# A change to a kernel

A Trainium2 kernel in raw Bass. Each change is traced through the code before it is run; then its result is given, and at the end why.

## The inputs

From the reference program:

~~~python
kernel_name = 'mk_gnn_resnorm_d2_gnn_r8_fd6dff'
_drawn_inputs = setup_inputs
def setup_inputs(seed: int=0):
    np.random.seed(seed)
    _w = jnp.asarray
    def _rec_inputs():
        import jax
        import jax.numpy as jnp
        _gk = jax.random.key(seed)
        x = -0.0009044 + 1 * jax.random.normal(jax.random.fold_in(_gk, 1), (12500, 16), jnp.float32)
        src = jax.random.randint(jax.random.fold_in(_gk, 2), (400000,), 0, 12500, jnp.int32)
        dst = jax.random.randint(jax.random.fold_in(_gk, 3), (400000,), 0, 12500, jnp.int32)
        _o = jnp.argsort(dst, stable=True)
        src = src[_o]
        dst = dst[_o]
        edge_attr_16 = 0.000189758 + 1.00013 * jax.random.normal(jax.random.fold_in(_gk, 11), (400000, 16), jnp.float32)
        edge_attr_2 = jax.random.uniform(jax.random.fold_in(_gk, 12), (400000, 2), jnp.float32, 0.0, 1)
        return (x, src, dst, edge_attr_16, edge_attr_2)
    x, src, dst, edge_attr_16, edge_attr_2 = _rec_inputs()
    def _L0_gnn_setup():
        import jax, jax.numpy as jnp
        import numpy as np
        N_NODES = 12500
        N_EDGES = 400000
        N_CH = 16
        DT_MIN, DT_MAX = (0.01, 2.0)
        EPS = 1e-06
        key = jax.random.key(seed)
        k1, k2, k3 = jax.random.split(key, 3)
        u = jax.random.normal(k1, (N_NODES, N_CH), dtype=jnp.float32)
        edge_index = jax.random.randint(k2, (2, N_EDGES), 0, N_NODES, dtype=jnp.int64)
        edge_attr = jax.random.uniform(k3, (N_EDGES, 2), dtype=jnp.float32)
        dt = jnp.full((1,), 0.2, dtype=jnp.float32)
        g = jnp.full((1,), 9.81, dtype=jnp.float32)
        return {'u': u, 'edge_index': edge_index, 'edge_attr': edge_attr, 'dt': dt, 'g': g}
    _L0_gnn_all = _L0_gnn_setup()
    _L0_gnn_in = {k: v for k, v in _L0_gnn_all.items() if k in ('dt', 'g')}
    del _L0_gnn_all
    def _L1_gnn_setup():
        import jax, jax.numpy as jnp
        import numpy as np
        N_NODES = 12500
        N_EDGES = 400000
        D_FEAT = 16
        key = jax.random.key(seed)
        k1, k2, k3 = jax.random.split(key, 3)
        x = jax.random.normal(k1, (N_NODES, D_FEAT), dtype=jnp.float32)
        edge_index = jax.random.randint(k2, (2, N_EDGES), 0, N_NODES, dtype=jnp.int64)
        edge_attr = jax.random.normal(k3, (N_EDGES, D_FEAT), dtype=jnp.float32)
        return {'x': x, 'edge_index': edge_index, 'edge_attr': edge_attr}
    _L1_gnn_all = _L1_gnn_setup()
    _L1_gnn_in = {k: v for k, v in _L1_gnn_all.items() if k in ()}
    del _L1_gnn_all
    return {'x': x, 'src': src, 'dst': dst, 'edge_attr_16': edge_attr_16, 'edge_attr_2': edge_attr_2, 'L0_gnn_dt': _L0_gnn_in['dt'], 'L0_gnn_g': _L0_gnn_in['g']}
def setup_inputs(seed=0):
    import zlib
    import numpy as np
    out = dict(_drawn_inputs(seed))
    spreads = {}
    factors = {}
    for name, (base, spread) in spreads.items():
        noise = np.random.default_rng([zlib.crc32(name.encode()), seed]).standard_normal(out[name].shape)
        drawn = base * np.exp(spread * noise) if base else spread * noise
        out[name] = jnp.asarray(drawn.astype(out[name].dtype))
    for name, factor in factors.items():
        out[name] = (out[name] * factor).astype(out[name].dtype)
    return out
~~~

## The kernel

This version passes the check below. Parts that the changes do not touch are left out, as marked.

~~~python
import concourse.bass as bass
from concourse import mybir
from contextlib import ExitStack
def gnn_kernel(nc, x, src, dst, edge_attr_16, edge_attr_2, dt_in, g_in, out):
    f32, bf16, f16, i32 = mybir.dt.float32, mybir.dt.bfloat16, mybir.dt.float16, mybir.dt.int32
    ALU = mybir.AluOpType
    ACT = mybir.ActivationFunctionType
    AX = mybir.AxisListType.X
    ds = bass.ds
    P = 128
    NODES, F = x.shape
    EDGES = src.shape[0]
    J = 25
    CH = P * J
    C = EDGES // CH
    assert C * CH == EDGES and C % 2 == 1 and C <= P and C >= 7
    LO = P // F
    HI = -(-NODES // LO)
    HB = -(-HI // 32) * 8
    HCOL = 4 * HB
    WIN = 112
    SPL = 3
    HLV = 2
    V = 2 * F + 2
    ONE = V - 1
    PADN = NODES + 140
    XR = 125
    XC = NODES // XR
    HT = -(-HI // P)
    FULLH = NODES // LO // P
    SIXTEENS = XR // 16 * 16
    RING, LEAD = 13, 12
    assert XR == C
    assert NODES <= 1 << 14 and WIN == 16 * 7
    EPS = 1e-5
    xparts_d = nc.dram_tensor("xparts_d", [PADN, SPL * F], bf16, kind="Internal").ap()
    rel_d = nc.dram_tensor("rel_d", [C, CH], f16, kind="Internal").ap()
# ... lines 38 to 42 left out
    with ctx:
        def sb(name, shape, dt):
            return ctx.enter_context(nc.sbuf_tensor(name, shape, dt))
        def pb(name, shape, dt):
            return ctx.enter_context(nc.psum_tensor(name, shape, dt))
        def sem(name):
            return ctx.enter_context(nc.semaphore(name))
        src_i = sb("src_i", [P, 2, J], i32)
        dst_i = sb("dst_i", [P, 2, J], i32)
        a2 = sb("a2", [P, 2, J * 2], f32)
        a16 = sb("a16", [P, 2, J * F], f32)
        x_src = sb("x_src", [P, 2, J * F], f32)
        xwin = sb("xwin", [P, SPL * F], bf16)
# ... lines 56 to 65 left out
        lo_i = sb("lo_i", [P, J], i32)
        hi_i = sb("hi_i", [P, J], i32)
        hi_f = sb("hi_f", [P, 2, J], f32)
        lo_hot = sb("lo_hot", [P, J, LO], f16)
        SPREAD = J * HLV * LO * F
        spread_lo = sb("spread_lo", [P, SPREAD + J * LO * F], f16)
        lo_rows = spread_lo[:, SPREAD:].rearrange("p (j l f) -> p j l f", l=LO, f=F)
        dx = sb("dx", [P, J], f32)
        w = sb("w", [P, J], f32)
        x_dst = sb("x_dst", [P, J, F], f32)
        x_dst_more = sb("x_dst_more", [P, J, F], f32)
        left = sb("left", [P, J, ONE], f32)
        pay = sb("pay", [P, J, F + 1], f32)
        parts = sb("parts", [P, J, SPL, V], bf16)
        halves = sb("halves", [P, J, HLV, F], f16)
        spread = spread_lo[:, 0:SPREAD].rearrange("p (j k l f) -> p j k l f", j=J, k=HLV, l=LO)
        fin_mem = sb("fin_mem", [P, HT * LO * V + 5 * HT * LO], f32)
        top = sb("top", [P, J], f32)
        scale = sb("scale", [P, 2, J], f32)
        unscale = sb("unscale", [P, J], f32)
        scaled = sb("scaled", [P, J, F], f32)
        hi_hot = sb("hi_hot", [P, RING, HCOL], bf16)
        dst_sum = sb("dst_sum", [P, PADN], f32)
        col_h = sb("col_h", [P, HCOL], f16)
        col_i = sb("col_i", [P, P], i32)
        col_f = sb("col_f", [P, P], f32)
        row_i = sb("row_i", [P, 1], i32)
        row_f = sb("row_f", [P, 1], f32)
        row_neg = sb("row_neg", [P, 1], f32)
        ident = sb("ident", [P, P], f32)
        ident_b = sb("ident_b", [P, P], bf16)
        x_fin = sb("x_fin", [P, HT, P], f32)
        before = sb("before", [P, P], f32)
# ... lines 99 to 104 left out
        base_all = sb("base_all", [P, P], f32)
        base_tab = sb("base_tab", [1, P], i32)
        more_tab = sb("more_tab", [1, P], i32)
        stage_tab = sb("stage_tab", [1, (C + 1) * 4], i32)
        gdt = sb("gdt", [P, 4], f32)
        ps_src = pb("ps_src", [P, 4, 512], f32)
        ps_x = pb("ps_x", [P, 3, 512], f32)
        ps_w = pb("ps_w", [P, 512], f32)
        PER = 10
        TPB = 512 * 4 // (P * 2)
        turned = ps_x[:, :, :].rearrange("p q n -> p (q n)").bitcast(bf16).rearrange("p (j e) -> p j e", e=P)
        turned_last = ps_w[:, 0:P // 2].bitcast(bf16)
        further_node = fin_mem[:, :].bitcast(bf16)[:, 0:J * P].rearrange("p (j e) -> p j e", e=P)
        x_rows = dst_sum[0:XR, 0:XC * F]
        x_rest = dst_sum[0:XR, XC * F:2 * XC * F].rearrange("p (n f) -> p n f", f=F)
        CLEAR = (2 * XC * F, 2 * XC * F + CH)
        dst_all = dst_sum[0:C, CLEAR[0]:CLEAR[1]].bitcast(i32)
        x_split = spread[:, :, :, :, :].rearrange("p j k l f -> p (j k l f)").bitcast(bf16)[0:XR, 0:XC * SPL * F] \
            .rearrange("p (n k f) -> p n k f", k=SPL, f=F)
# ... lines 124 to 137 left out
        dve_step = sem("dve_step")
# ... lines 139 to 149 left out
        dst_rel_ready = sem("dst_rel_ready")
# ... lines 151 to 156 left out
        slope_ready = sem("slope_ready")
        attr0_ready = sem("attr0_ready")
        attr_left_ready = sem("attr_left_ready")
        attr1_ready = sem("attr1_ready")
        pay_ready = sem("pay_ready")
        lo_ready = sem("lo_ready")
        lo_rows_ready = sem("lo_rows_ready")
        part0_ready = sem("part0_ready")
        left_ready = sem("left_ready")
        part1_ready = sem("part1_ready")
        parts_ready = sem("parts_ready")
        scaled_ready = sem("scaled_ready")
# ... lines 169 to 171 left out
        win_added = sem("win_added")
# ... lines 173 to 200 left out
        PAIRS = (C - 3) // 2
        def bc(ap, axis, n):
            u = ap.unsqueeze(axis)
            shape = list(u.shape)
            shape[axis] = n
            return u.to_broadcast(shape)
        def later(base, g, first):
            return nc.s_assert_within(base + (g - first + 1) * WIN, 0, NODES - 1,
                                      skip_runtime_bounds_check_because="windows are counted up to the one that holds the greatest dst")
        def further_span(eng, c):
            return nc.values_load_multi_w_load_instructions(more_tab[0:1, ds(c, 2)], engines=[eng.engine], min_val=0, max_val=C * (NODES // WIN))[1]
        def further_in(eng, span, body):
            first, last = span
            with eng.If(last > first):
                with eng.Fori(first, last) as g:
                    body(g, first)
        HALF = LO // 2
        turned_src = ps_src[:, :, :].rearrange("p q (h m) -> p (q h) m", m=P)
        def fin_bank(h, half):
            return [ps_x[:, 0, :], ps_x[:, 1, :], ps_x[:, 2, :], ps_w][h % 2 * 2 + half]
        big = fin_mem
        NF = HT * P
# ... lines 223 to 229 left out
        stat = big[:, HT * LO * V:HT * LO * V + 5 * HT * LO]
        H2 = HT // 2
        def stats(q, i=None):
            lo, hi = {None: (0, HT), 0: (0, H2), 1: (H2, HT)}[i]
            return stat[:, q * HT * LO + lo * LO:q * HT * LO + hi * LO]
        assert H2 <= 8 and HT - H2 <= 8
        TURN_AT, PART_AT = 3, 7
        TAIL = NODES * F - FULLH * P * P
        TROW, TCOL = TAIL // P, TAIL % P
        SUM_AT, ROWS_AT = 11, 0
        FIVES = J // 5
        EARLY = 3
        LATE_AT = {2: 1, 3: 1, 8: 2}
        PIECES = {2: ["x_of_dst"], 3: ["x_in", "rel2"], 4: ["dst_hot"], 5: ["diff"], 6: ["attr_left", "dst_hot"], 7: ["pay", "lo"],
                  8: ["dst_hot"], 9: ["scale", "dst_hot"], 10: ["scaled", "attr_parts"], 11: ["left", "dst_hot"], 12: ["parts"], 14: ["dst_rel"],
                  15: ["spread"], 16: ["spread"], 18: ["spread"], 19: ["spread"], 22: ["spread"], 23: ["spread"], 24: ["slope"]}
        FIRST_PIECES = {0: ["dst_rel", "slope"]}
        SECOND_PIECES = {0: ["attr_left", "rel2"] + ["dst_hot"] * 5 + ["attr_parts", "dst_rel", "x_of_dst", "x_in", "lo", "diff", "pay", "scale", "scaled", "left", "parts",
                            "slope"] + ["spread"] * 6}
        FIRST_HALF = ["dst_rel", "slope"]
        A_STEPS, B_STEPS, W_STEPS = 2, 19, 1
        NSTEP = A_STEPS + B_STEPS + W_STEPS
        HOTS_FREE, HOTS_READY = 5, 2
        def slot(j):
            return j % RING
        @block.sync
        def _(sp):
            def load_src(c, b):
                sp.dma_start(src_i[:, b, :], src_v[ds(c, 1), :, :].rearrange("o p j -> (o p) j")).then_inc(src_loaded[b], 16)
            def load_dst(c, b):
                sp.dma_start(dst_i[:, b, :], dst_v[ds(c, 1), :, :].rearrange("o p j -> (o p) j")).then_inc(dst_loaded[b], 16)
            def load_a2(c, b):
                sp.dma_start(a2[:, b, :], a2_v[ds(c, 1), :, :].rearrange("o p j -> (o p) j")).then_inc(a2_loaded[b], 16)
            def load_a16(c, b):
                sp.dma_start(a16[:, b, :], a16_v[ds(c, 1), :, :].rearrange("o p j -> (o p) j")).then_inc(a16_loaded[b], 16)
            def load_rel(c):
                sp.dma_start(rel_all[:, :, :].rearrange("p j e -> p (j e)"), rel_d[ds(c, 1), :].to_broadcast([P, CH])).then_inc(rel_loaded, 16)
            def load_window(c):
                base = sp.value_load(base_tab[0:1, ds(c, 1)], min_val=0, max_val=NODES - 1)
                sp.dma_start(xwin[0:WIN, :], xparts_d[ds(base, WIN), :]).then_inc(win_loaded, 16)
# ... lines 270 to 288 left out
            def reload_src(n, b):
                sp.wait_ge(pay_ready if isinstance(n, int) and n == 0 else lo_ready, n + 1)
                load_src(n + 2, b)
            def reload_edges(m, b):
                sp.wait_ge(dst_rel_ready, m + 1)
                load_dst(m + 2, b)
                sp.wait_ge(x_dst_ready, m + 1)
                load_window(m + 1)
                sp.wait_ge(node_diff_ready, m + 2)
                sp.sem_inc(rel_begun, 1)
                load_rel(m + 2)
                sp.wait_ge(slope_ready, m + 1)
                load_a2(m + 2, b)
                sp.wait_ge(attr_left_ready, m + 1)
                load_a16(m + 2, b)
# ... lines 304 to 336 left out
        def _(pool):
# ... lines 338 to 354 left out
            AHEAD, GROUP = 10, 5
# ... lines 356 to 362 left out
            nc.gpsimd.tensor_tensor(attr.rearrange("p h (l f) -> p (h l) f", f=F),
                                    sum_f.rearrange("p h l v -> p (h l) v")[:, :, F + 1:2 * F + 1],
                                    bc(stat[:, 2 * HT * LO:3 * HT * LO], 2, F), ALU.mult).then_inc(attr_ready, 1)
        @block.scalar
        def _(act):
# ... lines 368 to 372 left out
            act.wait_ge(x_loaded, 32)
            nc.scalar.copy(x_split[:, :, 0, :], x_rows.rearrange("p (n f) -> p n f", f=F)).then_inc(xpart0_ready, 1)
            act.wait_ge(xrest_ready, 1)
            nc.scalar.copy(x_split[:, :, 1, :], x_rest).then_inc(xpart1_ready, 1)
            act.wait_ge(zeros_ready, 1)
            act.dma_start(xparts_d[NODES:NODES + P, :], zeros[:, 0:SPL * F]).then_inc(xparts_stored, 16)
# ... lines 379 to 381 left out
            act.dma_start(xparts_rows[SIXTEENS:XR, :], split_rows[SIXTEENS:XR, :]).then_inc(xparts_stored, 16)
            nc.scalar.copy(dst_sum[:, 0:CLEAR[0]], zeros[:, 0:1].to_broadcast([P, CLEAR[0]])).then_inc(sums_clear, 1)
            nc.scalar.copy(dst_sum[:, CLEAR[1]:PADN], zeros[:, 0:1].to_broadcast([P, PADN - CLEAR[1]])).then_inc(sums_clear, 1)
            act.wait_ge(dst_max_ready, 1)
            nc.scalar.copy(dst_sum[:, CLEAR[0]:CLEAR[1]], zeros[:, 0:1].to_broadcast([P, CH])).then_inc(sums_clear, 1)
            def take_turned():
                for q in range(3):
                    nc.scalar.copy(further_node[0:WIN, q * TPB:(q + 1) * TPB, :], turned[0:WIN, q * TPB:(q + 1) * TPB, :])
                return nc.scalar.copy(further_node[0:WIN, J - 1, :], turned_last[0:WIN, :])
            def further_rows(n):
                base = act.value_load(base_tab[0:1, ds(n, 1)], min_val=0, max_val=NODES - 1)
                span = further_span(act, n)
                def more(g, first):
                    act.wait_ge(more_x, g + 1)
                    act.dma_start(xwin_more[0:WIN, :], xparts_d[ds(later(base, g, first), WIN), :]).then_inc(more_loaded, 16)
                    act.wait_ge(more_turned, g + 1)
                    take_turned().then_inc(more_evac, 1)
                further_in(act, span, more)
            def finish(n, k, b, first=False):
                further_rows(n)
                if not first:
                    attr_parts(n, k, b)
                if isinstance(n, int) and n == 0:
                    act.wait_ge(lo_ready, 1)
                    nc.scalar.copy(lo_rows[:, :, :, :], bc(lo_hot[:, :, :], 3, F)).then_inc(lo_rows_ready, 1)
                act.wait_ge(pay_ready, n + 1)
                nc.scalar.copy(parts[:, :, 0, 0:F + 1], pay[:, :, :]).then_inc(part0_ready, 1)
                act.wait_ge(scaled_ready, n + 1)
                if not (isinstance(n, int) and n == 0):
                    act.wait_ge(spread_ready, n * FIVES)
                nc.scalar.copy(halves[:, :, 0, :], scaled[:, :, :]).then_inc(half0_ready, 1)
                act.wait_ge(left_ready, n + 1)
                nc.scalar.copy(parts[:, :, 1, 0:F + 1], left[:, :, 0:F + 1]).then_inc(part1_ready, 1)
                if not (isinstance(n, int) and n == 0):
                    act.wait_ge(lo_ready, n + 1)
                    nc.scalar.copy(lo_rows[:, :, :, :], bc(lo_hot[:, :, :], 3, F)).then_inc(lo_rows_ready, 1)
            def attr_parts(m, k, b, first=False):
                act.wait_ge(a16_loaded[b], k * 16 + 16)
                if not first:
                    act.wait_ge(window_done, m)
                nc.scalar.copy(parts[:, :, 0, F + 1:2 * F + 1], a16[:, b, :].rearrange("p (j f) -> p j f", f=F)).then_inc(attr0_ready, 1)
                act.wait_ge(attr_left_ready, m + 1)
                nc.scalar.copy(parts[:, :, 1, F + 1:2 * F + 1], left[:, :, F + 1:2 * F + 1]).then_inc(attr1_ready, 1)
            def node_hot(m, b):
                act.wait_ge(rel_loaded, m * 16 + 16)
                if not (isinstance(m, int) and m == 0):
                    act.wait_ge(x_dst_ready, m)
                nc.scalar.activation(node_of_dst[:, :, :], rel_all[:, :, :], ACT.Abs, bias=row_neg[:, 0:1], scale=1.0).then_inc(node_diff_ready, 1)
                act.wait_ge(node_diff_ready, m + 1)
                nc.scalar.activation(node_of_dst[:, :, :], node_of_dst[:, :, :], ACT.Relu, bias=ones[:, 0:1], scale=-1.0).then_inc(node_hot_ready, 1)
            act.wait_ge(row_neg_ready, 1)
            node_hot(0, 0)
# ... lines 434 to 452 left out
            for q in (0, 2):
                nc.scalar.copy(src_t[:, q * HB:(q + 1) * HB], ps_src[:, q, 0:HB]).then_inc(src_in[0], 1)
            def half(t, i):
                return t[:, 0:H2, :] if i == 0 else t[:, H2:HT, :]
# ... lines 457 to 464 left out
        def _(pe):
            pe.wait_ge(tab_sum, 1)
            nc.tensor.matmul(ps_w[0:1, 0:C], lim[0:C, 0:1], ident[0:C, 0:C], start=True, stop=True)
            nc.tensor.matmul(ps_w[0:1, P:P + C + 1], more_f[0:C, :], before[0:C, 0:C + 1], start=True, stop=True)
            nc.tensor.matmul(ps_w[:, 2 * P:2 * P + C], ones[0:C, :], base_diag[0:C, 0:C], start=True, stop=True).then_inc(tab_sum, 1)
            pe.wait_ge(gi_done, 3)
            for q in range(4):
                nc.tensor.matmul(ps_src[:, q, 0:HB], zeros[:, :], col_h[:, q * HB:(q + 1) * HB], start=True, stop=False)
            def turn(hots):
                for j in range(J):
                    last = nc.tensor.transpose(turned[0:WIN, j, :] if j < 3 * TPB else turned_last[0:WIN, :], hots[:, j, :], ident_b[:, :])
                return last
            def take_row(nodes, window, j):
                return nc.tensor.matmul(ps_x[:, j // PER, (j % PER) * SPL * F:(j % PER + 1) * SPL * F],
                                        nodes[0:WIN, j, :], window, start=True, stop=True)
            def take_rows(nodes, window):
                for j in range(J):
                    last = take_row(nodes, window, j)
                return last
            def take_sum(hots, j):
                return nc.tensor.matmul(ps_w[0:SPL * V, 0:WIN], parts[:, j, :, :].rearrange("p k v -> p (k v)"),
                                        hots[:, j, :], start=(j == 0), stop=(j == J - 1))
            def sums(hots):
                for j in range(J):
                    last = take_sum(hots, j)
                return last
            def x_of_dst(m):
                pe.wait_ge(win_loaded, m * 16 + 16)
                pe.wait_ge(node_hot_ready, m + 1)
                take_rows(node_of_dst, xwin[0:WIN, :]).then_inc(x_dst_ready, 1)
            def further_rows(n):
                span = further_span(pe, n)
                def more(g, first):
                    pe.wait_ge(more_hot, g + 1)
                    turn(more_node).then_inc(more_turned, 1)
                    pe.wait_ge(more_loaded, g * 16 + 16)
                    pe.wait_ge(more_evac, g + 1)
                    take_rows(further_node, xwin_more[0:WIN, :]).then_inc(more_x, 1)
                further_in(pe, span, more)
                return span
            def window_sums(n, span, first=False):
                pe.wait_ge(dst_hot_ready, n + 1)
                pe.wait_ge(parts_ready, n + 1)
                if not first:
                    pe.wait_ge(win_added, n)
                sums(dst_of_node).then_inc(win_sum_ready, 1)
                further_sums(span)
            def further_sums(span):
                def more(g, first):
                    pe.wait_ge(more_dhot, g + 1)
                    sums(more_node).then_inc(more_sum, 1)
                further_in(pe, span, more)
            def first_matmul(out_bank, weights, moving, stop):
                return nc.tensor.matmul(out_bank, weights, moving, start=False, stop=stop)
            def matmul_again(out_bank, weights, moving, stop):
                return nc.tensor.add_instruction(mybir.InstMatmult(
                    name=nc.get_next_instruction_name(), engine=pe.engine, start_tensor_calc=False, stop_tensor_calc=stop,
                    tile_size=(P, P), tile_position=(0, 0), ldweights=False,
                    ins=[pe.lower_ap(moving), pe.lower_ap(weights)], outs=[pe.lower_ap(out_bank)]))
            def tile(c, j, stop, does_sums, does_rows):
                if j % HOTS_READY == 0:
                    pe.wait_ge(hi_hot_ready, c * J + j + min(HOTS_READY, J - j))
                for k in range(HLV):
                    weights = spread[:, j, k, :, :].rearrange("p l f -> p (l f)")
                    for q in range(4):
                        last = (matmul_again if q else first_matmul)(ps_src[:, q, 0:HB], weights, hi_hot[:, slot(j), q * HB:(q + 1) * HB],
                                                                     stop and k == HLV - 1)
                    if k == HLV - 1:
                        last.then_inc(hi_hot_free, 1)
                    first, count = (0, 1) if k == 0 else (1, 2)
                    for s in range((j - SUM_AT) * 3 + first, (j - SUM_AT) * 3 + first + count):
                        if does_sums and 0 <= s < J:
                            one = take_sum(dst_of_node, s)
                            if s == J - 1:
                                one.then_inc(win_sum_ready, 1)
                    r = (j - ROWS_AT) * 2 + k
                    if does_rows and 0 <= r < J:
                        one = take_row(node_of_dst, xwin[0:WIN, :], r)
                        if r == J - 1:
                            one.then_inc(x_dst_ready, 1)
            def turn_sums(h):
                n = min(P, HCOL - h * P)
                if h == 0:
                    pe.wait_ge(win_added, C)
                if h >= 2:
                    pe.wait_ge(fin_free, h - 1)
                for l in range(LO):
                    last = nc.tensor.transpose(fin_bank(h, l // HALF)[0:n, (l % HALF) * SPL * V:(l % HALF + 1) * SPL * V],
                                               dst_sum[0:SPL * V, h * P * LO + l:h * P * LO + l + (n - 1) * LO + 1:LO],
                                               ident[0:SPL * V, 0:SPL * V])
                last.then_inc(fin_dst, 1)
            def stage(c, finish, begin):
                if finish:
                    span = further_rows(c + 1)
                for j in range(J):
                    if j % 5 == 0:
                        pe.wait_ge(spread_ready, c * FIVES + (j // 5 + 1))
                    if j == SUM_AT and finish:
                        pe.wait_ge(dst_hot_ready, c + 2)
                        pe.wait_ge(parts_ready, c + 2)
                        pe.wait_ge(win_added, c + 1)
                    if j == ROWS_AT and begin:
                        pe.wait_ge(win_loaded, c * 16 + 48)
                        pe.wait_ge(node_hot_ready, c + 3)
                        pe.wait_ge(x_dst_added, c + 2)
                    tile(c, j, not finish and j == J - 1, finish, begin)
                    if j == SUM_AT + (J - 1) // 3 and finish:
                        further_sums(span)
                    if not finish and 0 <= j - TURN_AT < HT:
                        turn_sums(j - TURN_AT)
            pe.wait_ge(tables_ready, 1)
            x_of_dst(0)
            span = further_rows(0)
            pe.wait_ge(x_dst_added, 1)
            x_of_dst(1)
            window_sums(0, span, first=True)
            with pe.Fori(0, C - 2) as i:
                stage(i, True, True)
            stage(C - 2, True, False)
            stage(C - 1, False, False)
            nc.tensor.matmul(ps_w[0:1, 0:1], ident[:, 0:1], ident[:, 0:1], start=True, stop=True).then_inc(src_done, 1)
            for h in range(HT):
                n = min(P, HCOL - h * P)
                q = (h * P + n - 1) // HB
# ... lines 589 to 593 left out
        def _(dve):
            v = nc.vector
            count = [0]
            def step(ins):
                count[0] += 1
                ins.then_inc(dve_step, 1)
            def settle(base=0):
                dve.wait_ge(dve_step, base + count[0])
# ... lines 602 to 609 left out
            v.memset(more_rel[:, :], 0.0).then_inc(more_b, 1)
            step(v.memset(parts[:, :, :, :], 0.0))
            dve.wait_ge(gi_done, 3)
            step(v.tensor_copy(col_f[:, :], col_i[:, :]))
            step(v.tensor_copy(row_f[:, :], row_i[:, :]))
            v.tensor_scalar(row_neg[:, :], row_i[:, :], -1.0, None, ALU.mult).then_inc(row_neg_ready, 1)
            settle()
            step(v.memset(lim[:, 3:4], EPS))
# ... lines 618 to 624 left out
            dve.wait_ge(xpart0_ready, 1)
            v.tensor_tensor(x_rest, xr, x_split[:, :, 0, :], ALU.subtract).then_inc(xrest_ready, 1)
            dve.wait_ge(dst_all_loaded, 32)
            step(v.tensor_reduce(lim[0:C, 0:1], dst_all, AX, ALU.min))
            dve.wait_ge(xrest_ready, 1)
            dve.wait_ge(xpart1_ready, 1)
            v.tensor_tensor(x_split[:, :, 2, :], x_rest, x_split[:, :, 1, :], ALU.subtract).then_inc(xparts_ready, 1)
            settle()
            v.tensor_scalar(rel_split.rearrange("c (j p) -> c j p", p=P), dst_all.rearrange("c (p j) -> c j p", j=J),
                            lim[0:C, 0:1], None, ALU.subtract).then_inc(rel_ready, 1)
            v.tensor_reduce(lim[0:C, 1:2], dst_all, AX, ALU.max).then_inc(dst_max_ready, 1)
            dve.wait_ge(dst_max_ready, 1)
# ... lines 637 to 646 left out
            dve.wait_ge(tab_sum, 2)
            step(v.tensor_copy(base_tab[0:1, 0:C], ps_w[0:1, 0:C]))
            step(v.tensor_copy(more_tab[0:1, 0:C + 1], ps_w[0:1, P:P + C + 1]))
            settle()
            v.tensor_copy(base_all[:, 0:C], ps_w[:, 2 * P:2 * P + C]).then_inc(tables_ready, 1)
            dve.wait_ge(tables_ready, 1)
            by_stage = stage_tab[:, :].rearrange("o (s q) -> o q s", q=4)
# ... lines 654 to 659 left out
            def x_dst_add(out_t):
                for q in range(3):
                    n = min(PER, J - q * PER)
                    yield v.tensor_reduce(out_t[:, q * PER:q * PER + n, :],
                                          ps_x[:, q, 0:n * SPL * F].rearrange("p (j k f) -> p j f k", k=SPL, f=F), AX, ALU.add)
            done = {}
            def load_stage(s):
                before_last, last, after, base = nc.values_load_multi_w_load_instructions(
                    stage_tab[0:1, ds(s * 4, 4)], engines=[dve.engine], min_val=0, max_val=max(C * (NODES // WIN), NODES - 1))[1]
                done["window"] = (before_last, last)
                done["span"] = (last, after)
                done["base"] = base
            def finish(n, k, b, piece, base_step):
                def settle_here(mark=None):
                    dve.wait_ge(dve_step, base_step + (count[0] if mark is None else done[mark]))
                if piece == "x_of_dst":
                    if isinstance(n, int) and n == 0:
                        load_stage(n)
                    span = done["span"]
                    dve.wait_ge(x_dst_ready, n + 1)
                    dve.wait_ge(dst_rel_ready, n + 1)
                    for ins in x_dst_add(x_dst):
                        step(ins)
                    if "window_rel" in done:
                        settle_here("window_rel")
                    step(v.tensor_scalar(more_rel[:, :], dst_rel[:, b, :], 0.0, None, ALU.add))
                    done["x"] = count[0]
                    def more(g, first):
                        settle_here()
                        dve.wait_ge(more_a, g * 5 + 1)
                        v.tensor_scalar(more_rel[:, :], more_rel[:, :], float(-WIN), None, ALU.add).then_inc(more_a, 1)
                        dve.wait_ge(more_a, g * 5 + 2)
                        v.tensor_tensor(more_node[:, :, :], bc(more_rel[:, :], 2, WIN), bc(col_f[:, 0:WIN], 1, J), ALU.is_equal).then_inc(more_hot, 1)
                        dve.wait_ge(more_x, g + 2)
                        for ins in x_dst_add(x_dst_more):
                            ins.then_inc(more_a, 1)
                        dve.wait_ge(more_a, g * 5 + 5)
                        v.tensor_tensor(x_dst[:, :, :], x_dst[:, :, :], x_dst_more[:, :, :], ALU.add).then_inc(more_a, 1)
                    further_in(dve, span, more)
                if piece == "attr_parts":
                    dve.wait_ge(attr_left_ready, n + 1)
                    dve.wait_ge(attr1_ready, n + 1)
                    v.tensor_tensor(parts[:, :, 2, F + 1:2 * F + 1], left[:, :, F + 1:2 * F + 1], parts[:, :, 1, F + 1:2 * F + 1], ALU.subtract)
                if piece == "lo":
                    if isinstance(n, int) and n == 0:
                        dve.wait_ge(src_loaded[0], 16)
                    step(v.tensor_single_scalar(lo_i[:, :], src_i[:, b, :], LO - 1, ALU.bitwise_and))
                    step(v.tensor_single_scalar(hi_i[:, :], src_i[:, b, :], LO.bit_length() - 1, ALU.logical_shift_right))
                    settle_here()
                    step(v.tensor_copy(hi_f[:, b, :], hi_i[:, :]))
                    v.tensor_tensor(lo_hot[:, :, :], bc(lo_i[:, :], 2, LO), bc(col_i[:, 0:LO], 1, J), ALU.is_equal).then_inc(lo_ready, 1)
                if piece == "x_in":
                    settle_here("x")
                    dve.wait_ge(more_a, done["span"][1] * 5 + 1)
                    dve.sem_inc(x_dst_added, 1)
                if piece == "diff":
                    dve.wait_ge(gathered[b], (k + 1) * 16 * J)
                    xs = x_src[:, b, :].rearrange("p (j f) -> p j f", f=F)
                    step(v.tensor_tensor(x_dst[:, :, :], x_dst[:, :, :], xs, ALU.subtract))
                if piece == "pay":
                    settle_here()
                    v.tensor_tensor(pay[:, :, 0:F], x_dst[:, :, :], bc(w[:, :], 2, F), ALU.mult).then_inc(pay_ready, 1)
                if piece == "scale":
                    dve.wait_ge(pay_ready, n + 1)
                    step(v.tensor_reduce(top[:, :], pay[:, :, 0:F], AX, ALU.max, apply_absolute_value=True))
                    settle_here()
                    step(v.tensor_single_scalar(top[:, :].bitcast(i32), top[:, :].bitcast(i32), 0x7F800000, ALU.bitwise_and))
                    settle_here()
                    step(v.tensor_scalar(top[:, :].bitcast(i32), top[:, :].bitcast(i32), float(15 << 23), None, ALU.max))
                    settle_here()
                    step(v.tensor_scalar(unscale[:, :].bitcast(i32), top[:, :].bitcast(i32), -1.0, float(268 << 23), ALU.mult, ALU.add))
                    done["unscale"] = count[0]
                    step(v.tensor_scalar(scale[:, b, :].bitcast(i32), top[:, :].bitcast(i32), float(-(14 << 23)), None, ALU.add))
                if piece == "scaled":
                    settle_here("unscale")
                    v.tensor_tensor(scaled[:, :, :], pay[:, :, 0:F], bc(unscale[:, :], 2, F), ALU.mult).then_inc(scaled_ready, 1)
                if piece == "left":
                    dve.wait_ge(part0_ready, n + 1)
                    v.tensor_tensor(left[:, :, 0:F + 1], pay[:, :, :], parts[:, :, 0, 0:F + 1], ALU.subtract).then_inc(left_ready, 1)
                if piece == "parts":
                    dve.wait_ge(scaled_ready, n + 1)
                    dve.wait_ge(half0_ready, n + 1)
                    step(v.tensor_tensor(halves[:, :, 1, :], scaled[:, :, :], halves[:, :, 0, :], ALU.subtract))
                    done["half1"] = count[0]
                    dve.wait_ge(left_ready, n + 1)
                    dve.wait_ge(part1_ready, n + 1)
                    v.tensor_tensor(parts[:, :, 2, 0:F + 1], left[:, :, 0:F + 1], parts[:, :, 1, 0:F + 1], ALU.subtract).then_inc(parts_ready, 1)
                if piece == "rel2":
                    dve.wait_ge(dst_rel_ready, n + 1)
                    step(v.tensor_copy(dst_rel2[:, :, :], bc(dst_rel[:, b, :], 2, 2)))
                    done["rel2"] = count[0]
                if piece == "dst_hot":
                    at = done.setdefault(piece, 0)
                    done[piece] += 1
                    five = slice(at * 5, at * 5 + 5)
                    if at == 0:
                        settle_here("rel2")
                        if not (isinstance(n, int) and n == 0):
                            dve.wait_ge(win_sum_ready, n)
                    ins = v.tensor_tensor(dst_of_node[:, five, :].rearrange("p j (n t) -> p j n t", t=2),
                                          bc(col_h[:, 0:WIN].rearrange("p (n t) -> p n t", t=2), 1, 5),
                                          bc(dst_rel2[:, five, :], 2, WIN // 2), ALU.is_equal)
                    if at == FIVES - 1:
                        ins.then_inc(dst_hot_ready, 1)
                    else:
                        step(ins)
                if piece == "spread":
                    at = done.setdefault(piece, 0)
                    done[piece] += 1
                    if at == 0:
                        settle_here("half1")
                        dve.wait_ge(lo_rows_ready, n + 1)
                    spread_half(n, at // 2, at % 2)
                if piece == "attr_left":
                    attr_left(n, b)
            def attr_left(m, b):
                dve.wait_ge(attr0_ready, m + 1)
                v.tensor_tensor(left[:, :, F + 1:2 * F + 1], a16[:, b, :].rearrange("p (j f) -> p j f", f=F),
                                parts[:, :, 0, F + 1:2 * F + 1], ALU.subtract).then_inc(attr_left_ready, 1)
            def add_window(n, b, base_step):
                span = done["window"]
                base = nc.s_assert_within(done["base"], 0, NODES - 1,
                                          skip_runtime_bounds_check_because="it is the least dst of a chunk")
                dve.wait_ge(win_sum_ready, n + 1)
                if not (isinstance(n, int) and n == 0):
                    dve.wait_ge(win_added, n)
                win = dst_sum[0:SPL * V, ds(base, WIN)]
                v.tensor_tensor(win, win, ps_w[0:SPL * V, 0:WIN], ALU.add).then_inc(win_added, 1)
                step(v.tensor_scalar(more_rel[:, :], dst_rel[:, b, :], 0.0, None, ALU.add))
                def more(g, first):
                    dve.wait_ge(dve_step, base_step + count[0])
                    dve.wait_ge(win_added, n + 1)
                    dve.wait_ge(more_b, g * 2 + 1)
                    v.tensor_scalar(more_rel[:, :], more_rel[:, :], float(-WIN), None, ALU.add).then_inc(more_b, 1)
                    dve.wait_ge(more_b, g * 2 + 2)
                    v.tensor_tensor(more_node[:, :, :], bc(more_rel[:, :], 2, WIN), bc(col_f[:, 0:WIN], 1, J), ALU.is_equal).then_inc(more_dhot, 1)
                    dve.wait_ge(more_sum, g + 1)
                    wn = dst_sum[0:SPL * V, ds(later(base, g, first), WIN)]
                    v.tensor_tensor(wn, wn, ps_w[0:SPL * V, 0:WIN], ALU.add).then_inc(more_b, 1)
                further_in(dve, span, more)
                dve.wait_ge(more_b, span[1] * 2 + 1)
                dve.sem_inc(window_done, 1)
            def spread_half(n, five, q):
                if q == 0 and isinstance(n, int) and n == 0:
                    dve.wait_ge(xparts_stored, 64)
                elif q == 0:
                    dve.wait_ge(hi_hot_free, n * J + (five * 5 + 5 + LEAD - J))
                tiles = slice(five * 5, five * 5 + 5)
                ins = v.tensor_tensor(spread[:, tiles, q, :, :], lo_rows[:, tiles, :, :], bc(halves[:, tiles, q, :], 2, LO), ALU.mult)
                if q == HLV - 1:
                    ins.then_inc(spread_ready, 1)
            def begin(m, k, b, piece, base_step):
                if piece == "dst_rel":
                    dve.wait_ge(dst_loaded[b], k * 16 + 16)
                    v.tensor_scalar(dst_rel[:, b, :], dst_i[:, b, :], base_all[:, ds(m, 1)], None, ALU.subtract).then_inc(dst_rel_ready, 1)
                if piece == "slope":
                    dve.wait_ge(a2_loaded[b], k * 16 + 16)
                    step(v.tensor_scalar(dx[:, :], a2[:, b, 0:2 * J:2], 1e-6, None, ALU.max))
                    dve.wait_ge(dve_step, base_step + count[0])
                    step(v.reciprocal(w[:, :], dx[:, :]))
                    dve.wait_ge(dve_step, base_step + count[0])
                    v.tensor_tensor(pay[:, :, F], a2[:, b, 1:2 * J:2], w[:, :], ALU.mult).then_inc(slope_ready, 1)
            def one_hot(c, b, j):
                if j % HOTS_FREE == 0:
                    dve.wait_ge(hi_hot_free, c * J + j + min(HOTS_FREE, J - j))
                v.tensor_scalar(hi_hot[:, slot(j), :], col_h[:, :], hi_f[:, b, j:j + 1], scale[:, b, j:j + 1],
                                ALU.is_equal, ALU.mult).then_inc(hi_hot_ready, 1)
            def late(c, j):
                for _ in range(LATE_AT.get(j, 0)):
                    at = done.setdefault("late", 0)
                    done["late"] += 1
                    spread_half(c, EARLY + at // 2, at % 2)
            def steps_before(c):
                return start + A_STEPS + (A_STEPS + B_STEPS) + c * NSTEP
            def stage(c, b, k_next, k_later, tiles, does_begin, base_step, pieces=PIECES):
                count[0] = 0
# ... lines 836 to 841 left out
                for j in range(J):
# ... lines 843 to 845 left out
                    for piece in pieces.get(j, []):
                        if piece in FIRST_HALF:
                            if does_begin:
                                begin(c + 2, k_later, b, piece, base_step)
                        else:
                            finish(c + 1, k_next, 1 - b, piece, base_step)
            stage(-2, 0, 0, 0, False, True, start, FIRST_PIECES)
            dve.wait_ge(sums_clear, 3)
            stage(-1, 1, 0, 0, False, True, start + A_STEPS, SECOND_PIECES)
            with dve.Fori(0, PAIRS) as i:
                stage(i * 2, 0, i, i + 1, True, True, steps_before(i * 2))
                assert count[0] == NSTEP, count
                stage(i * 2 + 1, 1, i + 1, i + 1, True, True, steps_before(i * 2 + 1))
            stage(C - 3, 0, PAIRS, PAIRS + 1, True, True, steps_before(C - 3))
# ... lines 860 to 862 left out
            def fstep(ins):
                fin[0] += 1
                ins.then_inc(dve_step, 1)
            def fsettle():
                dve.wait_ge(dve_step, fin_base + fin[0])
            def op(ins):
                fstep(ins)
                fsettle()
            def part_sums(h):
                n = min(P, HCOL - h * P)
                dve.wait_ge(fin_dst, h + 1)
                for half in range(2):
                    last_add = v.tensor_reduce(sum_f[0:n, h, half * HALF:(half + 1) * HALF, :],
                                               fin_bank(h, half)[0:n, 0:HALF * SPL * V].rearrange("p (l k v) -> p l v k", k=SPL, v=V),
                                               AX, ALU.add)
                    fstep(last_add) if half == 0 else last_add.then_inc(fin_free, 1)
# ... lines 879 to 894 left out
            G = HT * LO
            nodes = lambda t: t.rearrange("p h (l f) -> p (h l) f", f=F)
            sums = sum_f.rearrange("p h l v -> p (h l) v")
            def blocks(t, i):
                return nodes(t if i is None else t[:, 0:H2, :] if i == 0 else t[:, H2:HT, :])
# ... lines 900 to 922 left out
            for n in range(2):
# ... lines 924 to 927 left out
                for i in range(2):
                    op(v.tensor_reduce(stats(3, i), blocks(u_all, i), AX, ALU.add))
                    op(v.tensor_scalar(stats(3, i), stats(3, i), 1.0 / F, None, ALU.mult))
                    v.tensor_tensor(blocks(u_all, i), blocks(u_all, i), bc(stats(3, i), 2, F), ALU.subtract).then_inc(centred, 1)
                for i in range(2):
                    dve.wait_ge(squared, n * 2 + i + 1)
# ... lines 934 to 939 left out
_INS = ['x', 'src', 'dst', 'edge_attr_16', 'edge_attr_2', 'L0_gnn_dt', 'L0_gnn_g']
def kernel(**inputs):
# ... lines 942 to 947 left out
    for name in _INS:
        a = _np.ascontiguousarray(inputs[name])
        arrays[f"in_{name}_dram"] = a
        args.append(nc.dram_tensor(f"in_{name}_dram", a.shape, _mybir.dt.from_np(a.dtype), kind="ExternalInput").ap())
    out = nc.dram_tensor("out_0_dram", inputs['x'].shape, _mybir.dt.float32, kind="ExternalOutput").ap()
# ... lines 953 to 956 left out
~~~

## The check

Each version is built for the chip and then run in the instruction-level simulator with its race detector on. The run must end, and the outputs must be finite and agree with the reference within bounds. A version can fail by a data race, a semaphore race, a deadlock, NaN or inf, wrong values, a read of memory that it has not written, or a refusal by the build. The simulator fills memory that was never written with NaN and refuses most reads of bytes that still belong to an earlier tile.

## Change 1, to the kernel above

~~~diff
--- before.py
+++ after.py
@@ -72,10 +72,9 @@
         lo_rows = spread_lo[:, SPREAD:].rearrange("p (j l f) -> p j l f", l=LO, f=F)
         dx = sb("dx", [P, J], f32)
         w = sb("w", [P, J], f32)
-        x_dst = sb("x_dst", [P, J, F], f32)
         x_dst_more = sb("x_dst_more", [P, J, F], f32)
-        left = sb("left", [P, J, ONE], f32)
-        pay = sb("pay", [P, J, F + 1], f32)
+        attr_rest = sb("attr_rest", [P, J, F], f32)
+        slope = sb("slope", [P, J], f32)
         parts = sb("parts", [P, J, SPL, V], bf16)
         halves = sb("halves", [P, J, HLV, F], f16)
         spread = spread_lo[:, 0:SPREAD].rearrange("p (j k l f) -> p j k l f", j=J, k=HLV, l=LO)
@@ -83,7 +82,6 @@
         top = sb("top", [P, J], f32)
         scale = sb("scale", [P, 2, J], f32)
         unscale = sb("unscale", [P, J], f32)
-        scaled = sb("scaled", [P, J, F], f32)
         hi_hot = sb("hi_hot", [P, RING, HCOL], bf16)
         dst_sum = sb("dst_sum", [P, PADN], f32)
         col_h = sb("col_h", [P, HCOL], f16)
@@ -111,6 +109,12 @@
         ps_x = pb("ps_x", [P, 3, 512], f32)
         ps_w = pb("ps_w", [P, 512], f32)
         PER = 10
+        PAY0 = P // 2
+        assert PAY0 + J * (F + 1) <= 512
+        pay = ps_w[:, PAY0:PAY0 + J * (F + 1)].rearrange("p (j v) -> p j v", v=F + 1)
+        x_dst = pay[:, :, 0:F]
+        scaled = ps_x[:, 1, 0:J * F].rearrange("p (j f) -> p j f", f=F)
+        left = ps_x[:, 2, 0:J * (F + 1)].rearrange("p (j v) -> p j v", v=F + 1)
         TPB = 512 * 4 // (P * 2)
         turned = ps_x[:, :, :].rearrange("p q n -> p (q n)").bitcast(bf16).rearrange("p (j e) -> p j e", e=P)
         turned_last = ps_w[:, 0:P // 2].bitcast(bf16)
@@ -236,7 +240,8 @@
         TURN_AT, PART_AT = 3, 7
         TAIL = NODES * F - FULLH * P * P
         TROW, TCOL = TAIL // P, TAIL % P
-        SUM_AT, ROWS_AT = 11, 0
+        SUM_AT, ROWS_AT = 11, 4
+        BANK_AT = ROWS_AT + PER // 2
         FIVES = J // 5
         EARLY = 3
         LATE_AT = {2: 1, 3: 1, 8: 2}
@@ -247,7 +252,7 @@
         SECOND_PIECES = {0: ["attr_left", "rel2"] + ["dst_hot"] * 5 + ["attr_parts", "dst_rel", "x_of_dst", "x_in", "lo", "diff", "pay", "scale", "scaled", "left", "parts",
                             "slope"] + ["spread"] * 6}
         FIRST_HALF = ["dst_rel", "slope"]
-        A_STEPS, B_STEPS, W_STEPS = 2, 19, 1
+        A_STEPS, B_STEPS, W_STEPS = 2, 20, 1
         NSTEP = A_STEPS + B_STEPS + W_STEPS
         HOTS_FREE, HOTS_READY = 5, 2
         def slot(j):
@@ -411,7 +416,7 @@
                     act.wait_ge(spread_ready, n * FIVES)
                 nc.scalar.copy(halves[:, :, 0, :], scaled[:, :, :]).then_inc(half0_ready, 1)
                 act.wait_ge(left_ready, n + 1)
-                nc.scalar.copy(parts[:, :, 1, 0:F + 1], left[:, :, 0:F + 1]).then_inc(part1_ready, 1)
+                nc.scalar.copy(parts[:, :, 1, 0:F + 1], left[:, :, :]).then_inc(part1_ready, 1)
                 if not (isinstance(n, int) and n == 0):
                     act.wait_ge(lo_ready, n + 1)
                     nc.scalar.copy(lo_rows[:, :, :, :], bc(lo_hot[:, :, :], 3, F)).then_inc(lo_rows_ready, 1)
@@ -421,7 +426,7 @@
                     act.wait_ge(window_done, m)
                 nc.scalar.copy(parts[:, :, 0, F + 1:2 * F + 1], a16[:, b, :].rearrange("p (j f) -> p j f", f=F)).then_inc(attr0_ready, 1)
                 act.wait_ge(attr_left_ready, m + 1)
-                nc.scalar.copy(parts[:, :, 1, F + 1:2 * F + 1], left[:, :, F + 1:2 * F + 1]).then_inc(attr1_ready, 1)
+                nc.scalar.copy(parts[:, :, 1, F + 1:2 * F + 1], attr_rest[:, :, :]).then_inc(attr1_ready, 1)
             def node_hot(m, b):
                 act.wait_ge(rel_loaded, m * 16 + 16)
                 if not (isinstance(m, int) and m == 0):
@@ -567,6 +572,8 @@
                         pe.wait_ge(win_loaded, c * 16 + 48)
                         pe.wait_ge(node_hot_ready, c + 3)
                         pe.wait_ge(x_dst_added, c + 2)
+                    if j == BANK_AT and begin:
+                        pe.wait_ge(parts_ready, c + 2)
                     tile(c, j, not finish and j == J - 1, finish, begin)
                     if j == SUM_AT + (J - 1) // 3 and finish:
                         further_sums(span)
@@ -576,6 +583,7 @@
             x_of_dst(0)
             span = further_rows(0)
             pe.wait_ge(x_dst_added, 1)
+            pe.wait_ge(parts_ready, 1)
             x_of_dst(1)
             window_sums(0, span, first=True)
             with pe.Fori(0, C - 2) as i:
@@ -678,6 +686,8 @@
                     span = done["span"]
                     dve.wait_ge(x_dst_ready, n + 1)
                     dve.wait_ge(dst_rel_ready, n + 1)
+                    if not (isinstance(n, int) and n == 0):
+                        dve.wait_ge(win_added, n)
                     for ins in x_dst_add(x_dst):
                         step(ins)
                     if "window_rel" in done:
@@ -699,7 +709,7 @@
                 if piece == "attr_parts":
                     dve.wait_ge(attr_left_ready, n + 1)
                     dve.wait_ge(attr1_ready, n + 1)
-                    v.tensor_tensor(parts[:, :, 2, F + 1:2 * F + 1], left[:, :, F + 1:2 * F + 1], parts[:, :, 1, F + 1:2 * F + 1], ALU.subtract)
+                    v.tensor_tensor(parts[:, :, 2, F + 1:2 * F + 1], attr_rest[:, :, :], parts[:, :, 1, F + 1:2 * F + 1], ALU.subtract)
                 if piece == "lo":
                     if isinstance(n, int) and n == 0:
                         dve.wait_ge(src_loaded[0], 16)
@@ -713,14 +723,16 @@
                     dve.wait_ge(more_a, done["span"][1] * 5 + 1)
                     dve.sem_inc(x_dst_added, 1)
                 if piece == "diff":
+                    dve.wait_ge(slope_ready, n + 1)
+                    step(v.tensor_copy(pay[:, :, F], slope[:, :]))
                     dve.wait_ge(gathered[b], (k + 1) * 16 * J)
                     xs = x_src[:, b, :].rearrange("p (j f) -> p j f", f=F)
                     step(v.tensor_tensor(x_dst[:, :, :], x_dst[:, :, :], xs, ALU.subtract))
                 if piece == "pay":
                     settle_here()
-                    v.tensor_tensor(pay[:, :, 0:F], x_dst[:, :, :], bc(w[:, :], 2, F), ALU.mult).then_inc(pay_ready, 1)
+                    v.tensor_tensor(pay[:, :, 0:F], x_dst, bc(w[:, :], 2, F), ALU.mult).then_inc(pay_ready, 1)
                 if piece == "scale":
-                    dve.wait_ge(pay_ready, n + 1)
+                    dve.wait_ge(part0_ready, n + 1)
                     step(v.tensor_reduce(top[:, :], pay[:, :, 0:F], AX, ALU.max, apply_absolute_value=True))
                     settle_here()
                     step(v.tensor_single_scalar(top[:, :].bitcast(i32), top[:, :].bitcast(i32), 0x7F800000, ALU.bitwise_and))
@@ -732,18 +744,19 @@
                     step(v.tensor_scalar(scale[:, b, :].bitcast(i32), top[:, :].bitcast(i32), float(-(14 << 23)), None, ALU.add))
                 if piece == "scaled":
                     settle_here("unscale")
-                    v.tensor_tensor(scaled[:, :, :], pay[:, :, 0:F], bc(unscale[:, :], 2, F), ALU.mult).then_inc(scaled_ready, 1)
+                    v.tensor_tensor(scaled, pay[:, :, 0:F], bc(unscale[:, :], 2, F), ALU.mult).then_inc(scaled_ready, 1)
                 if piece == "left":
                     dve.wait_ge(part0_ready, n + 1)
-                    v.tensor_tensor(left[:, :, 0:F + 1], pay[:, :, :], parts[:, :, 0, 0:F + 1], ALU.subtract).then_inc(left_ready, 1)
+                    v.tensor_tensor(left, pay, parts[:, :, 0, 0:F + 1], ALU.subtract).then_inc(left_ready, 1)
                 if piece == "parts":
                     dve.wait_ge(scaled_ready, n + 1)
                     dve.wait_ge(half0_ready, n + 1)
-                    step(v.tensor_tensor(halves[:, :, 1, :], scaled[:, :, :], halves[:, :, 0, :], ALU.subtract))
+                    step(v.tensor_tensor(halves[:, :, 1, :], scaled, halves[:, :, 0, :], ALU.subtract))
                     done["half1"] = count[0]
+                    settle_here()
                     dve.wait_ge(left_ready, n + 1)
                     dve.wait_ge(part1_ready, n + 1)
-                    v.tensor_tensor(parts[:, :, 2, 0:F + 1], left[:, :, 0:F + 1], parts[:, :, 1, 0:F + 1], ALU.subtract).then_inc(parts_ready, 1)
+                    v.tensor_tensor(parts[:, :, 2, 0:F + 1], left, parts[:, :, 1, 0:F + 1], ALU.subtract).then_inc(parts_ready, 1)
                 if piece == "rel2":
                     dve.wait_ge(dst_rel_ready, n + 1)
                     step(v.tensor_copy(dst_rel2[:, :, :], bc(dst_rel[:, b, :], 2, 2)))
@@ -774,7 +787,7 @@
                     attr_left(n, b)
             def attr_left(m, b):
                 dve.wait_ge(attr0_ready, m + 1)
-                v.tensor_tensor(left[:, :, F + 1:2 * F + 1], a16[:, b, :].rearrange("p (j f) -> p j f", f=F),
+                v.tensor_tensor(attr_rest[:, :, :], a16[:, b, :].rearrange("p (j f) -> p j f", f=F),
                                 parts[:, :, 0, F + 1:2 * F + 1], ALU.subtract).then_inc(attr_left_ready, 1)
             def add_window(n, b, base_step):
                 span = done["window"]
@@ -818,7 +831,7 @@
                     dve.wait_ge(dve_step, base_step + count[0])
                     step(v.reciprocal(w[:, :], dx[:, :]))
                     dve.wait_ge(dve_step, base_step + count[0])
-                    v.tensor_tensor(pay[:, :, F], a2[:, b, 1:2 * J:2], w[:, :], ALU.mult).then_inc(slope_ready, 1)
+                    v.tensor_tensor(slope[:, :], a2[:, b, 1:2 * J:2], w[:, :], ALU.mult).then_inc(slope_ready, 1)
             def one_hot(c, b, j):
                 if j % HOTS_FREE == 0:
                     dve.wait_ge(hi_hot_free, c * J + j + min(HOTS_FREE, J - j))
~~~

### Trace

1. Hunks in order.
 - SBUF `x_dst`, `left`, `pay` and `scaled` go; `attr_rest` [P,25,16] and `slope` [P,25] arrive.
 - `pay` becomes `ps_w` columns 64..488, `x_dst` its first 16 columns per j, `scaled` `ps_x` bank 1, `left` `ps_x` bank 2.
 - `ROWS_AT` goes 0→4, `BANK_AT` is 9, `B_STEPS` 19→20.
 - ACT's two part-1 copies read `left` and `attr_rest`.
 - PE waits on `parts_ready` at `BANK_AT` and before `x_of_dst(1)`.
 - DVE: `win_added` wait in "x_of_dst"; `slope` copy in "diff"; `part0_ready` in "scale"; extra settle in "parts"; `attr_left` and "slope" write the new buffers.

2. Sizes and legality. `PAY0` 64 + 25·17 = 489 ≤ 512; `scaled` has 400 columns and `left` 425. All are fp32, so the 4-byte write rule for PSUM holds. The Trainium skill's PSUM page says a VectorE instruction may take only one tensor input from PSUM. Checking each: `x_dst - xs` (SBUF), `x_dst * w` (SBUF), `pay * unscale` (SBUF), `pay - parts`, `scaled - halves`, `left - parts`, `x_dst + x_dst_more` all pair one PSUM tensor with an SBUF one. GpSimd and DMA name none of the moved tensors in the printed lines.

3. Step count. finish had x_dst_add 3, more_rel 1, lo 3, diff 1, scale 5, halves 1, rel2 1, dst_hot 4 = 19. The `slope` copy is one `step`, so 20. `NSTEP` is 23 and `steps_before` uses the same names, so the settles stay aligned.

4. Does `pay` in columns 64..488 collide with `take_sum`, which writes `ps_w[0:102, 0:112]`? Columns 64..111 overlap. Chunk c+1's sums run in stage c from j=11, behind `pe.wait_ge(parts_ready, c + 2)`. The readers of that chunk's `pay` are ACT's part0 copy (`part0_ready`, waited), the reduce (settled), `scaled` (`scaled_ready`, waited in "parts") and `left` (`left_ready`, waited). All precede the `parts_ready` increment. In the other direction, x_dst of chunk n is written after `dve.wait_ge(win_added, n)`, which follows the read of window n-1. The overlap is ordered both ways.

5. Further windows. `further_sums` also writes `ps_w`, but DVE ends `add_window` with `dve.wait_ge(more_b, span[1] * 2 + 1)`, so its last `ps_w` read is done. In `further_rows`, `turned_last` is columns 0..63 and `pay` starts at 64: no byte is shared. As for the bank, `settle_here()` precedes `more_hot`, so x_dst_add has completed before PE turns; DVE then waits `more_x` before touching `x_dst`, while ACT reads and PE writes in handshake (`more_turned`, `more_evac`). A transpose clears written bits, not data, so the held `x_dst` survives.

6. Is `win_added` waited for before DVE itself adds the window? The call of `add_window` stands in left-out lines of stage. The printed `if "window_rel" in done: settle_here("window_rel")` guards a `more_rel` write in "x_of_dst" against add_window's step in the same stage, with counts restarted by `count[0] = 0`, so that step precedes the piece. For stage -1, n=0 skips the wait. For stage 0, n=1, window 0 comes from `window_sums(0, ...)`, whose sums up to the `win_sum_ready` increment need nothing from DVE stage 0.

7. `ps_x` banks 1 and 2 against the next rows. Row r = (j-4)·2+k: j=4..8 give r=0..9, bank 0; j=9, k=0 gives r=10, bank 1; r=20 at j=14 is bank 2; r=24 at j=16 ends it. The wait at j=9 for `parts_ready` c+2 covers chunk c+1's `scaled` and `left`: the halves subtract is settled by the new `settle_here()`, ACT's halves copy by `half0_ready`, its `left` copy by `part1_ready`, and the final subtract carries the increment. Bank 0 is gated by `x_dst_added`. In the prologue `x_of_dst(1)` has `parts_ready` 1.

8. Could the wait at j=9 stall for ever? DVE issues "parts" at j=12. `one_hot` at j=10 needs `hi_hot_free` cJ+15; the spread formula `n*J + (five*5+5+LEAD-J)` shows an initial credit of about LEAD=12, so PE need only be through tile 2. `late` spreads need tiles of chunk c-1. ACT's chain needs `pay_ready`, `scaled_ready` and `spread_ready` (c+1)·5, the last given by `late` at j=8. PE's j=4 waits need "x_in" at DVE j=3 and node_hot for c+2, whose ACT wait is `x_dst_ready` c+2, made in stage c-1. None needs PE tile 9.

9. Prologue cycle: PE holds `x_of_dst(1)` until ACT's finish(0) and DVE stage -1 reach parts. Up to parts, apart from waits within or between ACT and DVE and the further windows' handshakes with PE, which PE makes before `x_of_dst(1)`, their printed waits are for loads, gathers and `x_dst_ready` 1. SP's `reload_edges(0)` needs `x_dst_ready` 1. A node_hot(2) ahead of finish(0) would close a cycle; that order is left out, and nothing printed puts it there.

10. Later `x_dst_ready`: it now comes at PE j=16, not 12. DVE stage c+1 wants it at j=2; `one_hot` there at j=0 already needs about 18 tiles of stage c. SP's next window waits on it and PE uses that at j=4 of the next stage. No cycle.

11. Bank conflicts between ACT and DVE. ACT reads `ps_w` (part0) after `pay_ready`; between "pay" and "scale" DVE works in SBUF, and "scale" now waits `part0_ready`. ACT reads bank 1 (`scaled`) while "left" reads `ps_w` and writes bank 2: separate banks. ACT reads bank 2 (`left`) while the halves subtract reads bank 1; the last subtract waits `part1_ready`. PE meanwhile writes bank 0 or `ps_src`. The Trainium skill orders safety by bank and quadrant, and no unsynchronised pair appears.

12. New names. `slope` is written by begin before `slope_ready`; "diff" waits n+1 and copies; the overwrite comes at j=24, after settles covering the copy. In stage -1, slope for chunk 1 follows "parts". `pay[:, :, F]` is filled before "pay", whose settle covers it, and ACT reads after `pay_ready`. `attr_rest` is written under `attr_left_ready`, read by ACT, then by DVE after `attr1_ready`. The in-place `pay = x_dst * w` has identical input and output patterns.

13. Accumulation. `take_sum` opens with `start=(j == 0)`, clearing `ps_w`'s bits, so DVE-written values in columns 64..111 are overwritten. No VectorE write lands in that bank mid-group. In stage C-1 `turn_sums` waits `win_added` C, when `pay`, `scaled` and `left` are dead.

14. Weighing. The riskiest new access is `x_dst`/`pay` sharing columns 64..111 with the window sums, closed by `dve.wait_ge(win_added, n)` and `parts_ready`. Left-out ACT ordering in the prologue is the remaining doubt. The forecast is a pass.

Verdict before the run: it passes the check (chance of passing: 83 in 100).

### Result

The version passed the check. It also gave the right result on a Trainium2 chip.

## Why change 1 passed

A near version failed with a data race:

~~~text
RaceCondition: Single-core race (core 0)
WRITE(ps_w) without proper synchronization with prior op READ(ps_w) which is DVE instruction #79, but this WRITE is only synchronized with DVE instructions through #71.
Prior Instruction I-3122 : DVE TensorTensor out=[dt.float32@dst_sum_set:R[DVE_tmp_3125][[12640, 102], [1, 112]]] in=[dt.float32@dst_sum_set:R[DVE_tmp_3125][[12640, 102], [1, 112]], dt.float32@ps_w_set:[[512, 102], [1, 112]]] op=AluOpType.add  update:S[win_added]++1
[cut]
~~~

From that version to this one:

~~~diff
--- before.py
+++ after.py
@@ -687,4 +687,6 @@
                     dve.wait_ge(x_dst_ready, n + 1)
                     dve.wait_ge(dst_rel_ready, n + 1)
+                    if not (isinstance(n, int) and n == 0):
+                        dve.wait_ge(win_added, n)
                     for ins in x_dst_add(x_dst):
                         step(ins)
~~~

The change puts `x_dst` inside `pay`, which is `ps_w` columns 64..488. The window sums occupy `ps_w[0:SPL * V, 0:WIN]`, 102 partitions by 112 columns, so columns 64..111 are shared. `add_window` for chunk n-1 reads them on DVE, and "x_of_dst" for chunk n then writes `x_dst` on the same queue.

The line that keeps this right is `dve.wait_ge(win_added, n)` before `for ins in x_dst_add(x_dst):`. The add for chunk n-1 is what raises `win_added` to n.

The near version lacks only that guarded wait. Its message names the prior read, I-3122, the `TensorTensor` add over `[[512, 102], [1, 112]]` of `ps_w` that updates `win_added`. The write was synchronized only through DVE instruction #71, not #79. The message does not print the writing instruction; it is likely the first `x_dst_add` reduce. `settle_here("window_rel")` stands after those reduces, so it does not help them.

The deciding rule is the checker's, read from the message together with the repair, since the message does not print the writer: program order on DVE does not order a read before a later overlapping write. Of same-engine data order the DVE page states a read-after-write hazard and says nothing of a write after a read, and no chip run of the near version is shown, so its effect there is not known. Before the change `x_dst` was an SBUF tensor of its own and needed no such wait.

The other direction is held by PE's `pe.wait_ge(parts_ready, c + 2)` before the sums.

The trace in hindsight. The forecast was right. Step 4 decided it: it finds the overlap in columns 64..111 and closes it both ways with `parts_ready` and `dve.wait_ge(win_added, n)`. Step 14 names the same access as the riskiest.

The recounts agree: 19 steps become 20 and `NSTEP` 23; 64 + 25·17 = 489; row 10 falls at j=9, row 20 at j=14 and row 24 at j=16.

Step 6 infers from the printed `window_rel` guard that `add_window`, whose call is left out, comes first, and step 9 leaves open where ACT's `node_hot(2)` stands. The pass shows that neither makes a deadlock in this run.

To carry over. When a change moves a buffer into a PSUM bank that the same engine already reads for something else, intersect the column ranges and look for a semaphore wait between that engine's earlier read and its first new write. A settle placed after the write, or queue order alone, did not satisfy the checker here.
